# A change to a kernel

A Trainium2 kernel in raw Bass. Each change is traced through the code before it is run; then its result is given, and at the end why.

## The inputs

From the reference program:

~~~python
kernel_name = 'mk_recurrent_d2_jaxref_r8_3c6b36'
~~~

The reference program's inputs, by name, type and shape:

~~~text
L0_attn_x: float32 [4, 512, 256]
L0_attn_W_q: float32 [256, 256]
L0_attn_W_kv: float32 [256, 256]
L0_attn_W_o: float32 [256, 256]
L0_ffn_router_w: float32 [64, 256]
L0_ffn_w_gate: float32 [64, 256, 96]
L0_ffn_w_up: float32 [64, 256, 96]
L0_ffn_w_down: float32 [64, 96, 256]
L1_attn_norm_w: float32 [256]
L1_attn_wq: float32 [2048, 256]
L1_attn_wk: float32 [2048, 256]
L1_attn_wv: float32 [2048, 256]
L1_attn_wo: float32 [256, 2048]
L1_attn_qA: float32 [16, 256]
L1_attn_qB: float32 [2048, 16]
L1_attn_kA: float32 [16, 256]
L1_attn_kB: float32 [2048, 16]
L1_attn_vA: float32 [16, 256]
L1_attn_vB: float32 [2048, 16]
L1_attn_oA: float32 [16, 2048]
L1_attn_oB: float32 [256, 16]
L1_ffn_gate_w: float32 [16, 256]
L1_ffn_sgate_w: float32 [1, 256]
L1_ffn_w13: float32 [16, 352, 256]
L1_ffn_w2: float32 [16, 256, 176]
L1_ffn_shared_gate_up_w: float32 [1408, 256]
L1_ffn_shared_down_w: float32 [256, 704]
~~~

## The kernel

This version passes the check below. Parts that the changes do not touch are left out, as marked.

~~~python
from contextlib import ExitStack
import concourse.bass as bass
import numpy as np
from concourse import mybir
F32 = mybir.dt.float32
BF16 = mybir.dt.bfloat16
U32 = mybir.dt.uint32
I32 = mybir.dt.int32
ALU = mybir.AluOpType
ACT = mybir.ActivationFunctionType
AX = mybir.AxisListType
P = 128
T = 2048
NB, SEQ, D = 4, 512, 256
NT = T // P
TPB = SEQ // P
DC = D // P
LN_EPS = 1e-5
H0, HD0 = 16, 16
E0, K0, CAP, F0 = 64, 8, 64, 96
# ... lines 21 to 23 left out
H1, DH, RANK, WIN = 16, 128, 16, 64
GH = 4
NG = H1 // GH
SCALE = DH ** -0.5
RMS_EPS = 1e-6
E1, K1, F1, FS = 16, 4, 176, 704
FC = -(-FS // P)
# ... lines 31 to 33 left out
def constants():
# ... lines 35 to 53 left out
    theta = (1.0 / 10000.0 ** (np.arange(DH // 2, dtype=np.float32) / np.float32(DH // 2))).astype(np.float32)
# ... lines 55 to 62 left out
def build(nc, io, dbg):
    ctx = ExitStack()
    with ctx:
        def sb(name, shape, dt=F32):
            return ctx.enter_context(nc.sbuf_tensor(name, shape, dt))
        def sem(name):
            return ctx.enter_context(nc.semaphore(name))
        def dram(name, shape, dt=F32):
            return nc.dram_tensor(name, shape, dt, kind="ExternalOutput" if name in dbg else "Internal").ap()
        xn_d = dram("xn_d", (T, D))
        y0_d = dram("y0_d", (SLOTS, D))
        wqk_d = dram("wqk_d", (NG, P, 2, DC, 512))
# ... lines 75 to 97 left out
        wv_sb = sb("wv_sb", [P, DC, H1 * DH])
        wo_sb = sb("wo_sb", [P, H1, D])
        dest = sb("dest", [P, NT, K0], U32)
        w8 = sb("w8", [P, NT, K0])
        pos8 = sb("pos8", [P, NT, K0])
        zsum = sb("zsum", [P, NT])
        rz = sb("rz", [P, NT])
        idx0 = sb("idx0", [P, PAIRS], U32)
        dest1 = sb("dest1", [P, NT, K1], U32)
        w4 = sb("w4", [P, NT, K1])
        gate1 = sb("gate1", [P, NT])
        idx1 = sb("idx1", [P, XT], U32)
        etab = sb("etab", [1, XT], I32)
        ARENA = 127 * 256
        arena = sb("arena", [P, ARENA])
        class Region:
            def __init__(self):
                self.at = 0
            def take(self, parts, *shape, dt=F32):
                n = int(np.prod(shape))
                words = n if dt in (F32, U32, I32) else (n + 1) // 2
                a = arena[0:parts, self.at:self.at + words]
                self.at += words
                assert self.at <= ARENA, self.at
                if dt is not F32:
                    a = a.bitcast(dt)
                if len(shape) == 2:
                    a = a.rearrange("p (a b) -> p a b", a=shape[0])
                if len(shape) == 3:
                    a = a.rearrange("p (a b c) -> p a b c", a=shape[0], b=shape[1])
                if len(shape) == 4:
                    a = a.rearrange("p (a b c d) -> p a b c d", a=shape[0], b=shape[1], c=shape[2])
                return a
        ps = [ctx.enter_context(nc.psum_tensor(f"ps{k}", [P, 512], F32)) for k in range(8)]
        turn = {e: sem(f"turn_{e}") for e in ("pe", "act", "dve", "pool", "sp")}
        stage = sem("stage")
        STAGES = [0]
        def rest(eng, name):
            eng.sem_inc(turn[name], 1)
        def stage_end(eng, k):
            eng.drain().then_inc(stage, 1)
            eng.wait_ge(stage, 5 * (k + 1))
        CR = 2
        def done(eng, s, t, per=1, cr=CR):
            eng.wait_ge(s, (t + 1 + cr) * per)
        def free(eng, s, t, per=1, cr=CR):
            eng.wait_ge(s, (t + 1) * per)
        AHEAD = 4
        LORA_ORDER = (2, 0, 1)
        def upto(eng, s, k):
            eng.wait_ge(s, k + 1 + AHEAD)
        names = {}
        def loop_sem(name, by, per=1, cr=CR):
            s = sem(name)
            names.setdefault(by, []).append((s, per * cr))
            return s
        class Landed:
            def __init__(self, name, n=1, buffers=2):
                self.s = [loop_sem(f"{name}{u}", "sp", 16 * n, 1) for u in range(buffers)]
                self.n, self.buffers = n, buffers
            def done(self, eng, t, u):
                eng.wait_ge(self.s[u], 16 * self.n // self.buffers * (t - u) + 32 * self.n)
            def free(self, eng, t, u):
                eng.wait_ge(self.s[u], 16 * self.n // self.buffers * (t - u) + 16 * self.n)
        consts_in, w0_in, wvo_in, wqk_in, lora_in, w0_mm = (
            sem(n) for n in ("consts_in", "w0_in", "wvo_in", "wqk_in", "lora_in", "w0_mm"))
        lora_mm, lora_add, lora_scaled, wqk_out = (sem(n) for n in ("lora_mm", "lora_add", "lora_scaled", "wqk_out"))
        x_in = sem("x_in")
        var_ready, std_ready, stats_ready = sem("var_ready"), sem("std_ready"), sem("stats_ready")
# ... lines 167 to 175 left out
        nrm_sq = sem("nrm_sq")
        chosen0, counted0, exp0_in, exp0_done, table0_in, table0_mm = (
            sem(n) for n in ("chosen0", "counted0", "exp0_in", "exp0_done", "table0_in", "table0_mm"))
# ... lines 179 to 181 left out
        y_ready = loop_sem("y_ready", "pool", 1, AHEAD)
        yT_ps = loop_sem("yT_ps", "pe", 1, AHEAD)
        yT_rd = loop_sem("yT_rd", "act", 1, AHEAD)
        s0_ps = loop_sem("s0_ps", "pe", 1, AHEAD)
        s0_rd = loop_sem("s0_rd", "act", 1, AHEAD)
        ic_ready = loop_sem("ic_ready", "pool", 1, AHEAD)
        xg_in = [sem(f"xg_in{u}") for u in range(4)]
        we_in = Landed("we_in", 3, 4)
        xgT_ps = loop_sem("xgT_ps", "pe", 1, AHEAD)
        xgT_rd = loop_sem("xgT_rd", "act", 1, AHEAD)
        gu_ps = loop_sem("gu_ps", "pe", 1, AHEAD)
        sg_ready = loop_sem("sg_ready", "act", 1, AHEAD)
        hm_ready = loop_sem("hm_ready", "dve", 1, AHEAD)
# ... lines 195 to 205 stand in the diff
        xn2_ready = loop_sem("xn2_ready", "act")
        xn2_kept = loop_sem("xn2_kept", "dve")
        xn2_out = Landed("xn2_out")
        tr5_ps = loop_sem("tr5_ps", "pe")
        tr5_rd = loop_sem("tr5_rd", "act")
        tr5_out = Landed("tr5_out", 2)
        lg5_ps = loop_sem("lg5_ps", "pe")
        lg5_rd = loop_sem("lg5_rd", "dve")
        chosen, counted, ranked, exp5_in, exp5_done, table_in, table_mm = (
            sem(n) for n in ("chosen", "counted", "ranked", "exp5_in", "exp5_done", "table_in", "table_mm"))
        tabs_in = sem("tabs_in")
        h_in = Landed("h_in", 2)
        proj_mm = loop_sem("proj_mm", "pe", 1, AHEAD)
# ... lines 219 to 235 left out
        w13_in = sem("w13_in")
        ic7_ready = loop_sem("ic7_ready", "pool", 1, AHEAD)
        xs_in = [sem(f"xs_in{u}") for u in range(4)]
# ... lines 239 to 248 left out
        y1_kept = sem("y1_kept")
        shared_in = sem("shared_in")
        xb_in = [sem(f"xb_in{u}") for u in range(2)]
# ... lines 252 to 258 left out
        yr_in = [sem(f"yr_in{u}") for u in range(2)]
# ... lines 260 to 263 left out
        NC0 = NT * K0
# ... lines 265 to 268 left out
        mxA0 = R1.take(P, NT, K0)
        idA0 = R1.take(P, NC0)
        exA0 = lgA0
        ex8 = R1.take(P, NT, K0)
# ... lines 273 to 280 left out
        ohe = R1.take(P, NT, K0, E0, dt=BF16)
        at_prod = R1.at
        prod = R1.take(P, NT, K0, E0)
# ... lines 284 to 294 left out
        R1.at = at_ohe
        tab_rhs = R1.take(P, NC0, 2 * PAIRS, dt=BF16)
        R1.at = at_prod
        ohlo = R1.take(P, NC0, P, dt=BF16)
        R1.at = at_prod
        assert R1.at <= at_ohhi
        R1.at = at_ohhi
        mk0 = R1.take(P, NT, E0, dt=BF16)
        R1.at = at_prod
        ohs = [R1.take(P, NT, K0 // 2, E0, dt=BF16), R1.take(P, NT, K0 // 4, E0, dt=BF16)]
        R1.at = at_s2
        xn = R1.take(P, 2, D)
        xnT = R1.take(P, 2, DC, P)
        sq = R1.take(P, 2, 2 * D)
        assert R1.at <= at_w
        R1.at = at_ohe
        lg = R1.take(P, 2, E0)
        mx = R1.take(P, 2, 8)
        mi = R1.take(P, 2, 8, dt=U32)
        w0_raw = R1.take(P, 3, DC, D)
        fwd = R1.take(P, DC, D)
# ... lines 316 to 323 stand in the diff
        ic3 = R3.take(P, 4, 1, dt=U32)
        xg = R3.take(P, 4, D)
        xgT = R3.take(P, 4, DC, P)
        sg0 = R3.take(F0, 4, P)
        hm0 = R3.take(F0, 4, P)
        y0 = R3.take(P, 4, D)
# ... lines 330 to 337 stand in the diff
        tr5 = R5.take(P, 2, 2, DC, P)
        lg5 = R5.take(P, 2, E1 + 1)
        mx5 = R5.take(P, 2, 8)
        mi5 = R5.take(P, 2, 8, dt=U32)
        lgA = R5.take(P, NT, E1 + 1)
        mxA = R5.take(P, NT, K1)
        idA = R5.take(P, NT, K1)
        end_of_4 = R5.at
        R5.at = 0
        exA = R5.take(P, NT, E1)
        zA = R5.take(P, NT)
        sgA = R5.take(P, NT)
        ohA = R5.take(P, NT, K1, E1, dt=BF16)
        mkA = R5.take(P, NT, E1, dt=BF16)
        cnt = [R5.take(P, NT, E1) for _ in range(3)]
        rank = R5.take(P, NT, E1)
        ntl_i = R5.take(P, E1, dt=I32)
        ntl = [R5.take(P, E1) for _ in range(3)]
        prodA = R5.take(P, NT, K1, E1)
        dstA = R5.take(P, NT * K1)
        tileA = R5.take(P, NT * K1)
        dstI = R5.take(P, NT * K1, dt=I32)
        loA = R5.take(P, NT * K1, dt=I32)
        hiA = R5.take(P, NT * K1, dt=I32)
        ohhiA = R5.take(P, NT * K1, XT, dt=BF16)
        tab5 = R5.take(P, NT * K1, 2 * XT, dt=BF16)
# ... lines 364 to 372 stand in the diff
        qr = R6.take(P, 2, SEQ)
        kr = R6.take(P, 2, WIN + SEQ)
        vv = [R6.take(P, TPB, GH * DH) for _ in range(2)]
        sm = R6.take(P, TPB, KW)
        mn = R6.take(P, TPB)
        pp = [R6.take(P, TPB, 2 * P) for _ in range(2)]
        rs = R6.take(P, TPB)
        ri = R6.take(P, TPB)
        pT = R6.take(P, 2, 2 * KW)
        oT = [R6.take(P, GH, SEQ) for _ in range(2)]
        R6_gap = R6.at
        R6.at = max(R6.at, end_of_4)
        R6_tail = R6.at
# ... lines 386 to 394 left out
        R7.at = max(R7.at, R6_gap)
# ... lines 396 to 398 left out
        assert R7.at <= R6_tail
# ... lines 400 to 409 left out
        mix1 = wo_flat[:, 4 * D:6 * D].rearrange("p (u d) -> p u d", u=2)
        h1T = wo_flat[:, 8 * D:10 * D].rearrange("p (u n) -> p u n", u=2)
        g1 = wo_flat[:, 10 * D:12 * D].rearrange("p (u d) -> p u d", u=2)
        fin = wo_flat[:, 6 * D:8 * D].rearrange("p (u d) -> p u d", u=2)
        ic7 = sb("ic7", [P, 4], U32)
        ic8 = sb("ic8", [P, 2, K1], U32)
        sg1 = sb("sg1", [P, 2, F1])
        h1 = sb("h1", [P, 2, F1])
        block = ctx.enter_context(nc.Block())
        NPAIR = NB * NG // 2
        def by_pairs(eng, body):
            with eng.Fori(0, NPAIR - 1) as i:
                body(i, False)
# ... lines 423 to 441 stand in the diff
                body(2 * i + 1, 1)
                body(2 * i + 2, 0)
            body(NT - 1, 1, last=True)
        def flat(a):
            return a.rearrange("p a b -> p (a b)")
        def row(a):
            return a.rearrange("p a b -> p (a b)")
        def credit(eng, name):
            for s, n in names.get(name, []):
                eng.sem_inc(s, n)
        def pipelined(front, back, eng):
            front(0, 0)
            with eng.Fori(0, NT // 2 - 1) as i:
# ... lines 455 to 462 left out
        def _(sp):
            credit(sp, "sp")
            sp.dma_start(x_sb[:, :, :], io["x"].rearrange("(n p) d -> p n d", p=P)).then_inc(x_in, 16)
            for k, name in enumerate(("wq0", "wkv0", "wo0T")):
                sp.dma_start(w0_raw[:, k], io[name].rearrange("(c p) n -> p c n", p=P)).then_inc(w0_in, 16)
            sp.dma_start(fwd, io["fwd"].rearrange("(c p) n -> p c n", p=P)).then_inc(w0_in, 16)
            sp.dma_start(back, io["back"].rearrange("(c p) n -> p c n", p=P)).then_inc(w0_in, 16)
            for t, name in ((ident, "ident"), (tri, "tri"), (iota, "iota"), (pid, "pid"), (tile_id, "tile_id"), (norm_w, "norm_w")):
                sp.dma_start(t[:, :], io[name]).then_inc(consts_in, 16)
            sp.dma_start(rtT[:, :, :], io["rtT"].rearrange("(c p) n -> p c n", p=P)).then_inc(consts_in, 16)
            sp.dma_start(gtT[:, :, :], io["gtT"].rearrange("(c p) n -> p c n", p=P)).then_inc(consts_in, 16)
            sp.dma_start(wv_sb[:, :, :], io["wvT"].rearrange("(c p) n -> p c n", p=P)).then_inc(wvo_in, 16)
            sp.dma_start(wo_sb[:, :, :], io["woT"].rearrange("(h p) n -> p h n", p=P)).then_inc(wvo_in, 16)
            stage_end(sp, 0)
            with sp.Fori(0, NT // 2) as i:
                for u in range(2):
                    t = 2 * i + u
                    done(sp, xn_ready, t)
                    sp.dma_start(xn_d[bass.ds(t * P, P), :], xn[:, u]).then_inc(xn_stored.s[u], 16)
            for u in range(2):
                xn_stored.done(sp, NT - 2 + u, u)
            stage_end(sp, 1)
            def load_experts(j, u):
                upto(sp, y0_ps, j - 4)
                for g, name in ((0, "w_gate"), (1, "w_up")):
                    sp.dma_start(wgu_e[:, u, 4 * g:4 * g + 4, :],
                                 io[name][bass.ds(2 * j, 2)].rearrange("e (c p) f -> p (e c) f", p=P)).then_inc(we_in.s[u], 16)
                sp.dma_start(wd_e[:, u], io["w_down"][bass.ds(2 * j, 2)].rearrange("e f d -> f e d")).then_inc(we_in.s[u], 16)
            def store_outputs(j, u):
                upto(sp, y0_rd, j)
                sp.dma_start(y0_d[bass.ds(j * P, P), :], y0[:, u]).then_inc(y0_out.s[u], 16)
            for j in range(3):
                load_experts(j, j)
            stage_end(sp, 2)
            with sp.Fori(0, PAIRS // 4 - 1) as i:
                for k in range(4):
                    load_experts(4 * i + k + 3, (k + 3) % 4)
                    store_outputs(4 * i + k, k)
            for k in range(4):
                if k == 0:
                    load_experts(PAIRS - 1, 3)
# ... lines 504 to 511 stand in the diff
            for u in range(4):
                y0_out.done(sp, PAIRS - 4 + u, u)
            stage_end(sp, 3)
            for dst, name in ((cos, "cos"), (sin, "sin"), (mask0, "mask_first"), (mask1, "mask")):
                sp.dma_start(dst, io[name]).then_inc(tabs_in, 16)
            with sp.Fori(0, NT // 2) as i:
                for u in range(2):
                    t = 2 * i + u
                    done(sp, xn2_ready, t)
                    sp.dma_start(xn2_d[bass.ds(t * P, P), :], xn2[:, u]).then_inc(xn2_out.s[u], 16)
                    done(sp, tr5_rd, t)
                    sp.dma_start(hT_d[bass.ds(t, 1)].rearrange("a p c n -> p (a c) n"), tr5[:, u, 0]).then_inc(tr5_out.s[u], 16)
                    sp.dma_start(xT_d[bass.ds(t, 1)].rearrange("a p c n -> p (a c) n"), tr5[:, u, 1]).then_inc(tr5_out.s[u], 16)
            for u in range(2):
                xn2_out.done(sp, NT - 2 + u, u)
                tr5_out.done(sp, NT - 2 + u, u)
            def load_group(n, g, b, gg):
                sp.dma_start(wqk[gg], wqk_d[bass.ds(g, 1)].rearrange("a p s c n -> p (a s) c n")).then_inc(h_in.s[gg], 16)
                sp.dma_start(hT[gg], hT_d[bass.ds(b * TPB, TPB)].rearrange("n p c t -> p n c t")).then_inc(h_in.s[gg], 16)
            sp.wait_ge(wqk_out, 16 * 8)
# ... lines 532 to 538 left out
            sp.dma_start(sgw, io["sguT"].rearrange("(c p) f -> p c f", p=P)).then_inc(shared_in, 16)
            sp.dma_start(sdw[:, 0:FC - 1], io["sdT"][0:(FC - 1) * P, :].rearrange("(c p) d -> p c d", p=P)).then_inc(shared_in, 16)
            sp.dma_start(sdw[0:FS - (FC - 1) * P, FC - 1], io["sdT"][(FC - 1) * P:FS, :]).then_inc(shared_in, 16)
            with sp.Fori(1, NPAIR) as i:
# ... lines 543 to 546 left out
            sp.dma_start(w13, io["w13T"].rearrange("(c p) e f -> p c e f", p=P)).then_inc(w13_in, 16)
            sp.dma_start(w2a, io["w2T"][:, 0:P, :].rearrange("e f d -> f e d")).then_inc(w13_in, 16)
            sp.dma_start(w2b, io["w2T"][:, P:F1, :].rearrange("e f d -> f e d")).then_inc(w13_in, 16)
            upto(sp, xb_used, 0)
            load_batch(2)
            with sp.Fori(0, XT // 4) as i:
# ... lines 553 to 556 left out
            for u in range(4):
                y1_out.done(sp, XT - 4 + u, u)
            sp.sem_inc(y1_kept, 1)
            def store_out(t, u):
                done(sp, fin_ready, t)
                sp.dma_start(io["out"][bass.ds(t * P, P), :], fin[:, u]).then_inc(out_done.s[u], 16)
# ... lines 563 to 566 left out
            with sp.Fori(TPB // 2, NT // 2) as i:
                for u in range(2):
                    store_out(2 * i + u, u)
            for u in range(2):
                out_done.done(sp, NT - 2 + u, u)
        @block.tensor
        def _(pe):
# ... lines 574 to 586 left out
            def front(t, u):
                done(pe, xn_ready, t)
                free(pe, xnT_rd, t)
# ... lines 590 to 592 left out
            def back_(t, u):
                done(pe, xnT_rd, t)
                free(pe, lg_rd, t)
                for c in range(DC):
                    pe.matmul(ps[4 + u][:, 0:E0], xnT[:, u, c], rtT[:, c, :], start=(c == 0), stop=(c == DC - 1))
                free(pe, qkv_rd, t)
# ... lines 599 to 640 left out
            with pe.Fori(1, NB - 1) as b:
# ... lines 642 to 654 left out
            def expert_up(j, u):
                we_in.done(pe, j, u)
# ... lines 657 to 680 left out
            with pe.Fori(0, PAIRS // 4 - 1) as i:
                for k in range(4):
                    experts(i, k, False)
            for k in range(4):
                experts(PAIRS // 4 - 1, k, True)
            stage_end(pe, 3)
            def follow(t, u):
                done(pe, xn2_ready, t)
                free(pe, tr5_rd, t)
                for k, a in ((0, hh2), (1, xn2)):
                    for c in range(DC):
                        last = pe.transpose(ps[u][:, (2 * k + c) * P:(2 * k + c + 1) * P], a[:, u, c * P:(c + 1) * P], ident[:, :])
                last.then_inc(tr5_ps, 1)
                done(pe, tr5_rd, t)
                free(pe, lg5_rd, t)
# ... lines 696 to 717 stand in the diff
            pe.wait_ge(table_in, 1)
            pe.wait_ge(tab_tiles, 1)
            for n in range(NT * K1):
                last = pe.matmul(ps[6][:, 0:2 * XT], ohloA[:, n], tab5[:, n], start=(n == 0), stop=(n == NT * K1 - 1))
            last.then_inc(table_mm, 1)
            stage_end(pe, 4)
            def project(h, gg, hh):
                for s in range(2):
                    upto(pe, swap_rd, 2 * h + s - 2)
                    for c in range(DC):
                        last = pe.matmul(ps[s][:, :], wqk[gg][:, s, c, hh * DH:(hh + 1) * DH], hT[gg][:, :, c, :],
                                         start=(c == 0), stop=(c == DC - 1))
                    last.then_inc(proj_mm, 1)
            def values(n, g, gg, q):
                if q == 0:
                    h_in.done(pe, n, gg)
# ... lines 734 to 757 left out
            def attend(h, n, gg, hh):
# ... lines 759 to 761 left out
                for q in range(TPB):
# ... lines 763 to 765 left out
                    last = pe.matmul(ps[7][:, q * P:(q + 1) * P], vv[gg][:, q, hh * DH:(hh + 1) * DH], pT[:, q // 2, at + WIN:at + KW],
                                     start=True, stop=(q == 0), skip_group_check=True)
                    if q:
                        last = pe.matmul(ps[7][:, q * P:q * P + WIN], vv[gg][:, q - 1, hh * DH:(hh + 1) * DH],
# ... lines 770 to 782 left out
            h_in.done(pe, 0, 0)
# ... lines 784 to 806 left out
            def shared_up(b, c):
                n, rows = FC * b + c, min(P, FS - c * P)
                upto(pe, hs_ready, n - 2)
                for g in range(2):
                    for d in range(DC):
                        last = pe.matmul(ps[2 * (c % 2) + g][0:rows, :], sgw[:, d, g * FS + c * P:g * FS + c * P + rows],
# ... lines 813 to 815 left out
            def shared_down(b, k, after_routed):
# ... lines 817 to 821 left out
                for c in range(FC):
                    rows = min(P, FS - c * P)
                    last = pe.matmul(ps[4 + k][:, 0:D], hsT[0:rows, c, k * P:(k + 1) * P], sdw[0:rows, c], start=(c == 0), stop=(c == FC - 1))
                last.then_inc(ys_ps, 1)
            def shared(b, after_routed):
# ... lines 827 to 831 left out
                for k in range(TPB):
                    shared_down(b, k, after_routed)
                    if k == 0:
                        pe.sem_inc(xb_used, 1)
# ... lines 836 to 883 left out
            with pe.Fori(0, XT // 4 - 1) as i:
# ... lines 885 to 892 left out
        def _(act):
# ... lines 894 to 897 left out
            def normed(t, u):
                free(act, xnT_ps, t)
                xn_stored.free(act, t, u)
                nc.scalar.activation(xn[:, u], row(x_sb[:, bass.ds(t, 1), :]), ACT.Identity,
                                     bias=nmr[:, bass.ds(t, 1)], scale=rstd[:, bass.ds(t, 1)]).then_inc(xn_ready, 1)
            def turned(t, u):
                done(act, xnT_ps, t)
                free(act, qkv_ps, t)
                nc.scalar.activation(flat(xnT[:, u]), ps[u][:, 0:D], ACT.Copy).then_inc(xnT_rd, 1)
            def qkv_out(t, u):
                done(act, qkv_ps, t)
                nc.scalar.activation(row(qkv[:, bass.ds(t, 1), :]), ps[2 + u][:, :], ACT.Copy).then_inc(qkv_rd, 1)
# ... lines 910 to 913 left out
            with act.Fori(0, NT // 2 - 2) as i:
# ... lines 915 to 925 left out
            done(act, ss_ready, NT - 1)
            nc.scalar.activation(flat(ss), flat(ss), ACT.Sqrt).then_inc(nrm_sq, 1)
            stage_end(act, 1)
            def sum_out(t, u):
                upto(act, cum_ps, t)
                upto(act, y_ready, t - 2)
                nc.scalar.activation(cs[:, u], ps[u][:, 0:D], ACT.Copy).then_inc(cum_rd, 1)
            def spectral(b, last_batch):
                for tt in range(TPB):
# ... lines 935 to 937 left out
                    nc.scalar.activation(flat(yT[:, u]), ps[2 + u][:, 0:D], ACT.Copy).then_inc(yT_rd, 1)
# ... lines 939 to 941 left out
                    nc.scalar.activation(row(s_sb[:, bass.ds(t, 1), :]), ps[4 + u][:, 0:D], ACT.Copy).then_inc(s0_rd, 1)
# ... lines 943 to 949 left out
            with act.Fori(1, NB - 1) as b:
# ... lines 951 to 953 left out
            def rows_out(j, u):
                upto(act, xgT_ps, j)
                upto(act, gu_ps, j - 4)
                nc.scalar.activation(flat(xgT[:, u]), ps[u % 2][:, 0:D], ACT.Copy).then_inc(xgT_rd, 1)
# ... lines 958 to 960 left out
                nc.scalar.activation(sg0[:, u], ps[2 + u % 2][0:F0, 0:P], ACT.Silu).then_inc(sg_ready, 1)
            def experts(i, k, last_pairs):
                j = 4 * i + k
                if not (last_pairs and k >= 2):
                    rows_out(j + 2, (k + 2) % 4)
                if not (last_pairs and k == 3):
                    gate_out(j + 1, (k + 1) % 4)
            rows_out(0, 0)
            rows_out(1, 1)
            gate_out(0, 0)
            with act.Fori(0, PAIRS // 4 - 1) as i:
                for k in range(4):
                    experts(i, k, False)
# ... lines 974 to 1005 stand in the diff
                xn2_out.free(act, t, u)
                nc.scalar.activation(xn2[:, u], row(x_sb[:, bass.ds(t, 1), :]), ACT.Identity,
                                     bias=nmr[:, bass.ds(t, 1)], scale=rstd[:, bass.ds(t, 1)])
                act.drain()
                nc.scalar.activation(hh2[:, u], xn2[:, u], ACT.Copy, scale=rms[:, bass.ds(t, 1)]).then_inc(xn2_ready, 1)
                done(act, tr5_ps, t)
# ... lines 1012 to 1018 stand in the diff
            nc.scalar.activation(sgA, lgA[:, :, E1], ACT.Exp, scale=-1.0)
            act.drain().then_inc(exp5_done, 1)
            stage_end(act, 4)
            def swap(h):
                for s in range(2):
                    k = 2 * h + s
                    upto(act, cos_rd, k)
                    upto(act, rope_done, k - 2)
                    nc.scalar.activation(qk_s[0:64, s], ps[s][64:P, :], ACT.Copy)
                    nc.scalar.activation(qk_s[64:P, s], ps[s][0:64, :], ACT.Copy).then_inc(swap_rd, 1)
            def value_out(n, gg, q):
                upto(act, v_ps, n * TPB + q)
                nc.scalar.activation(vv[gg][:, q], ps[2][:, :], ACT.Copy).then_inc(v_rd, 1)
            def exponentials(h, u):
# ... lines 1033 to 1035 left out
                for q in range(TPB):
                    nc.scalar.activation(pp[u][:, q, P - WIN:2 * P], sm[:, q], ACT.Exp, bias=mn[:, q:q + 1], scale=-1.0,
# ... lines 1038 to 1055 left out
            def evacuate(dst, src):
                nc.scalar.activation(dst, src, ACT.Copy)
            def shared_gate(b, c):
                n, rows = FC * b + c, min(P, FS - c * P)
                upto(act, gus_ps, n)
                upto(act, hs_ready, n - 2)
                nc.scalar.activation(sgs[0:rows, c % 2], ps[2 * (c % 2)][0:rows, :], ACT.Silu).then_inc(sgs_ready, 1)
            for c in range(FC):
                shared_gate(0, c)
            def rows_out(j, u):
                upto(act, xsT_ps, j)
                upto(act, gu1_ps, j - 4)
                nc.scalar.activation(flat(xsT[:, u]), ps[u % 2][:, 0:D], ACT.Copy).then_inc(xsT_rd, 1)
# ... lines 1069 to 1072 left out
            def h_out(s_in, s_free, s_out, j, u):
                upto(act, s_in, j)
                upto(act, s_free, j - 2)
                nc.scalar.activation(h1T[:, u, 0:P], ps[4 + u][:, 0:P], ACT.Copy)
                nc.scalar.activation(h1T[0:F1 - P, u, P:2 * P], ps[4 + u][0:F1 - P, P:2 * P], ACT.Copy)
# ... lines 1078 to 1088 left out
            with act.Fori(0, XT // 4 - 1) as i:
# ... lines 1090 to 1093 left out
            def out_gate(t, u):
                done(act, sum_done, t)
                free(act, fin_ready, t)
# ... lines 1097 to 1109 left out
        def _(dve):
# ... lines 1111 to 1135 left out
            with dve.Fori(0, NT) as t:
                nc.vector.bn_stats(row(stat6[:, bass.ds(t, 1), :]), row(x_sb[:, bass.ds(t, 1), :]))
            statistics(slice(0, NT), 1)
            stage_end(dve, 0)
            def front(t, u):
                done(dve, qkv_ps, t)
# ... lines 1142 to 1149 left out
                nc.vector.tensor_copy(idA0[:, bass.ds(t * K0, K0)], mi[:, u])
            def back_(t, u):
                done(dve, sq_ready, t)
# ... lines 1153 to 1169 left out
            nc.vector.tensor_tensor(ex8, mxA0, mxA0[:, :, 0:1].to_broadcast([P, NT, K0]), ALU.subtract)
            nc.vector.tensor_copy(tileA0.rearrange("p (n k) -> p n k", k=K0), tile_id[:, :].unsqueeze(2).to_broadcast([P, NT, K0]))
            dve.drain().then_inc(exp0_in, 1)
            dve.wait_ge(counted0, 1)
            for k in range(K0):
                for half in range(2):
                    at = slice(half * NT // 2, (half + 1) * NT // 2)
# ... lines 1177 to 1203 left out
            nc.vector.tensor_tensor(ex8, ex8, rz[:, :].unsqueeze(2).to_broadcast([P, NT, K0]), ALU.mult)
# ... lines 1205 to 1210 left out
            nc.vector.tensor_scalar(w8[:, :, :], pos8[:, :, :], float(CAP), None, ALU.is_lt)
            dve.drain()
            nc.vector.tensor_tensor(ex8, ex8, rz[:, :].unsqueeze(2).to_broadcast([P, NT, K0]), ALU.mult)
            dve.drain()
            nc.vector.tensor_tensor(w8[:, :, :], w8[:, :, :], ex8, ALU.mult)
# ... lines 1216 to 1223 left out
                nc.vector.tensor_tensor(hm0[:, u], ps[2 + u % 2][0:F0, P:2 * P], sg0[:, u], ALU.mult).then_inc(hm_ready, 1)
            def experts(i, k, last_pairs):
                j = 4 * i + k
                if not (last_pairs and k == 3):
                    h_product(j + 1, (k + 1) % 4)
                upto(dve, y0_ps, j)
                y0_out.free(dve, j, k)
                nc.vector.tensor_copy(y0[:, k], ps[4 + k % 2][:, 0:D]).then_inc(y0_rd, 1)
            h_product(0, 0)
            with dve.Fori(0, PAIRS // 4 - 1) as i:
                for k in range(4):
                    experts(i, k, False)
            for k in range(4):
# ... lines 1237 to 1251 stand in the diff
                dve.drain()
# ... lines 1253 to 1271 stand in the diff
                nc.vector.reciprocal(rms[:, at], var[:, at])
                dve.drain()
                nc.vector.tensor_tensor(tmpb[:, at], tmpb[:, at], rms[:, at], ALU.mult)
                dve.drain()
                nc.vector.tensor_scalar(tmpb[:, at], tmpb[:, at], RMS_EPS, None, ALU.add)
                dve.drain().then_inc(var_ready, 1)
                dve.wait_ge(std_ready, 2 * g + 3)
                nc.vector.reciprocal(rms[:, at], tmpb[:, at])
                dve.drain().then_inc(stats_ready, 1)
            def follow(t, u):
                done(dve, xn2_ready, t)
                nc.vector.tensor_copy(row(s_sb[:, bass.ds(t, 1), :]), xn2[:, u]).then_inc(xn2_kept, 1)
                done(dve, lg5_ps, t)
                nc.vector.tensor_copy(lg5[:, u], ps[2 + u][:, 0:E1 + 1]).then_inc(lg5_rd, 1)
                dve.drain()
                nc.vector.max(mx5[:, u], lg5[:, u, 0:E1])
                nc.vector.tensor_copy(row(lgA[:, bass.ds(t, 1), :]), lg5[:, u])
                dve.drain()
                nc.vector.max_index(mi5[:, u], mx5[:, u], lg5[:, u, 0:E1])
# ... lines 1291 to 1297 stand in the diff
            nc.vector.tensor_tensor(w4[:, :, :], mxA, mxA[:, :, 0:1].to_broadcast([P, NT, K1]), ALU.subtract)
            dve.drain().then_inc(exp5_in, 1)
            for n in range(0, NT, 4):
                nc.vector.tensor_tensor(ohA[:, n:n + 4].rearrange("p n k e -> p (n k) e"),
                                        iota_bf[:, 0:E1].unsqueeze(1).to_broadcast([P, 4 * K1, E1]),
                                        flat(idA[:, n:n + 4]).unsqueeze(2).to_broadcast([P, 4 * K1, E1]), ALU.is_equal)
            dve.drain()
            nc.vector.tensor_tensor(mkA, ohA[:, :, 0], ohA[:, :, 1], ALU.add)
            nc.vector.tensor_tensor(rank, ohA[:, :, 2], ohA[:, :, 3], ALU.add)
            dve.drain()
            nc.vector.tensor_tensor(mkA, mkA, rank, ALU.add)
            dve.drain().then_inc(chosen, 1)
            dve.wait_ge(counted, 1)
# ... lines 1311 to 1387 left out
            def masked(h):
# ... lines 1389 to 1391 left out
                for q in range(TPB):
                    mask = mask0 if q == 0 else mask1
                    nc.vector.tensor_tensor_reduce(out=sm[:, q], in0=ps[3 + q // 2][:, (q % 2) * KW:(q % 2 + 1) * KW], in1=mask,
                                                   scale=-SCALE, scalar=3e38, op0=ALU.add, op1=ALU.min,
# ... lines 1396 to 1440 left out
            def shared_product(b, c):
                n, rows = FC * b + c, min(P, FS - c * P)
                upto(dve, sgs_ready, n)
                upto(dve, ys_ps, TPB * b - 1)
                nc.vector.tensor_tensor(hsT[0:rows, c], sgs[0:rows, c % 2], ps[2 * (c % 2) + 1][0:rows, :], ALU.mult).then_inc(hs_ready, 1)
# ... lines 1446 to 1454 left out
            def routed(i, k, last_tiles):
# ... lines 1456 to 1459 left out
                y1_out.free(dve, j, k)
                nc.vector.tensor_copy(y1s[:, k], ps[6 + k % 2][:, 0:D]).then_inc(y1_rd, 1)
            product(sg1_ready, h1T_ps, h1_ready, 0, 0)
            with dve.Fori(0, XT // 4 - 1) as i:
# ... lines 1464 to 1467 left out
            def sum_up(t, k):
                u = k % 2
                dve.wait_ge(yr_in[u], 16 * K1 // 2 * (t - u) + 16 * K1)
                free(dve, g1_ready, t)
# ... lines 1472 to 1480 left out
            def result(t, k):
                u = k % 2
                done(dve, g1_ready, t)
                out_done.free(dve, t, u)
# ... lines 1485 to 1508 left out
        def _(pool):
            credit(pool, "pool")
            stage_end(pool, 0)
            with pool.Fori(0, NT // 2) as i:
                for u in range(2):
                    t = 2 * i + u
                    done(pool, qkv_rd, t)
                    free(pool, ss_ready, t)
# ... lines 1517 to 1542 left out
            with pool.Fori(0, NT // 2 - 1) as i:
                for u in range(2):
                    normalise(2 * i + u + 2, u)
                    products(2 * i + u, u)
            for u in range(2):
                products(NT - 2 + u, u)
            stage_end(pool, 2)
            with pool.Fori(0, PAIRS // 4) as i:
                for u in range(4):
                    j = 4 * i + u
                    upto(pool, xgT_ps, j - 4)
                    rest(pool, "pool")
                    nc.gpsimd.tensor_copy(ic3[:, u], idx0[:, bass.ds(j, 1)]).then_inc(ic_ready, 1)
                    upto(pool, ic_ready, j)
                    rest(pool, "pool")
# ... lines 1558 to 1571 stand in the diff
                                                bounds_check=SLOTS - 1, oob_is_err=False).then_inc(yg_in[u], 16)
            pool.wait_ge(ohhi_ready, 1)
            nc.gpsimd.tensor_tensor(tab5[:, :, XT:2 * XT], ohhiA, tileA.unsqueeze(2).to_broadcast([P, NT * K1, XT]), ALU.mult)\
                .then_inc(tab_tiles, 1)
            stage_end(pool, 4)
            pool.wait_ge(tabs_in, 64)
            def sine(h):
                for s in range(2):
                    upto(pool, swap_rd, 2 * h + s)
                    rest(pool, "pool")
                    nc.gpsimd.tensor_tensor(qk_s[:, s], qk_s[:, s], sin, ALU.mult).then_inc(sin_done, 1)
            def normalized(h, u):
                upto(pool, rs_done, h)
# ... lines 1585 to 1599 left out
            with pool.Fori(0, XT // 4) as i:
# ... lines 1601 to 1609 left out
            with pool.Fori(0, NT // 2) as i:
                for u in range(2):
                    t = 2 * i + u
                    free(pool, sum_done, t)
                    rest(pool, "pool")
                    nc.gpsimd.tensor_copy(ic8[:, u], row(dest1[:, bass.ds(t, 1), :])).then_inc(ic8_ready, 1)
                    done(pool, ic8_ready, t)
# ... lines 1617 to 1620 left out
def kernel(**inputs):
# ... lines 1622 to 1639 left out
    io = {k: nc.dram_tensor(f"in_{k}", v.shape, F32, kind="ExternalInput").ap() for k, v in laid.items()}
    io["out"] = nc.dram_tensor("out", (T, D), F32, kind="ExternalOutput").ap()
    build(nc, io, DEBUG)
    r = run_bass_kernel_spmd(nc, [{f"in_{k}": v for k, v in laid.items()}], core_ids=[0])
    return r.results[0]["out"].reshape(NB, SEQ, D)
~~~

## The check

Each version is built for the chip and then run in the instruction-level simulator with its race detector on. The run must end, and the outputs must be finite and agree with the reference within bounds. A version can fail by a data race, a semaphore race, a deadlock, NaN or inf, wrong values, a read of memory that it has not written, or a refusal by the build. The simulator fills memory that was never written with NaN and refuses most reads of bytes that still belong to an earlier tile.

## Change 1, to the kernel above

~~~diff
--- before.py
+++ after.py
@@ -195,11 +195,12 @@
         y0_ps = loop_sem("y0_ps", "pe", 1, AHEAD)
         y0_rd = loop_sem("y0_rd", "dve", 1, AHEAD)
         y0_out = Landed("y0_out", 1, 4)
-        ic4_ready = loop_sem("ic4_ready", "pool")
-        yg_in = [sem(f"yg_in{u}") for u in range(2)]
+        ic4_ready = loop_sem("ic4_ready", "pool", 1, AHEAD)
+        yg_in = [sem(f"yg_in{u}") for u in range(4)]
         zeroed = sem("zeroed")
         mix_begun = loop_sem("mix_begun", "act")
         mix_done = loop_sem("mix_done", "dve")
+        yg_used = loop_sem("yg_used", "dve", 1, AHEAD)
         g_ready = loop_sem("g_ready", "act")
         x1_done = loop_sem("x1_done", "dve")
         ohhi_ready, tab_tiles = sem("ohhi_ready"), sem("tab_tiles")
@@ -316,8 +317,8 @@
         back = R1.take(P, DC, D)
         R3 = Region()
         wqk_raw = R3.take(P, 2, DC, H1 * DH)
-        lora_a = R3.take(RANK, 3, D)
-        lora_b = R3.take(RANK, 3, H1 * DH)
+        lora_a = R3.take(2 * 32 + RANK, D)
+        lora_b = R3.take(2 * 32 + RANK, H1 * DH)
         lora_oa = R3.take(RANK, H1 * DH)
         lora_ob = R3.take(RANK, D)
         at_end_w = R3.at
@@ -330,8 +331,8 @@
         assert R3.at <= at_w
         R5 = Region()
         R5.at = at_end_w
-        ic4 = R5.take(P, 2 * K0, 1, dt=U32)
-        yg = R5.take(P, 2, K0, D)
+        ic4 = R5.take(P, 4 * K0, 1, dt=U32)
+        yg = R5.take(P, 4, K0, D)
         mix = R5.take(P, 2, D)
         xn2 = R5.take(P, 2, D)
         hh2 = R5.take(P, 2, D)
@@ -364,9 +365,8 @@
         tab5f = R5.take(P, XT)
         etmp = R5.take(1, XT, E1)
         etf = R5.take(1, XT)
-        assert R5.at <= at_end_w
-        R5.at = at_end_w + 2 * K0
         ohloA = R5.take(P, NT * K1, P, dt=BF16)
+        assert R5.at <= at_end_w + 4 * K0 + 4 * K0 * D
         R6 = Region()
         qk_c = R6.take(P, 2, SEQ)
         qk_s = R6.take(P, 2, SEQ)
@@ -423,19 +423,17 @@
             body(NPAIR - 1, True)
         SUM_AFTER = ((None, None, 0, 1), (2, 3, 4, 5))
         GT = 4
-        def by_groups(eng, begin, finish, between, follow):
-            for g in range(NT // GT + 1):
-                with eng.Fori(0, GT // 2) as i:
-                    for u in range(2):
-                        t = GT * g + 2 * i + u
-                        if g < NT // GT:
-                            begin(t, u)
-                        if g:
-                            follow(t - GT, u)
-                        if g < NT // GT:
-                            finish(t, u)
-                if g < NT // GT:
-                    between(g)
+        def by_groups(begin, finish, low_rank, between, follow):
+            for t in range(NT):
+                begin(t)
+                if t >= GT:
+                    follow(t - GT, t % 2)
+                finish(t, t % 2)
+                low_rank(t)
+                if t % GT == GT - 1:
+                    between(t // GT)
+            for t in range(NT - GT, NT):
+                follow(t, t % 2)
         def over_tiles(eng, body):
             body(0, 0, first=True)
             with eng.Fori(0, NT // 2 - 1) as i:
@@ -504,8 +502,8 @@
                     sp.dma_start(lora_oa, io["oA"]).then_inc(lora_in, 16)
                     sp.dma_start(lora_ob, io["oBT"]).then_inc(lora_in, 16)
                     for j, (an, bn) in ((2, ("vA", "vBT")), (0, ("qA", "qBT")), (1, ("kA", "kBT"))):
-                        sp.dma_start(lora_a[:, j], io[an]).then_inc(lora_in, 16)
-                        sp.dma_start(lora_b[:, j], io[bn]).then_inc(lora_in, 16)
+                        sp.dma_start(lora_a[32 * j:32 * j + RANK, :], io[an]).then_inc(lora_in, 16)
+                        sp.dma_start(lora_b[32 * j:32 * j + RANK, :], io[bn]).then_inc(lora_in, 16)
                     for j, wn in enumerate(("wqT", "wkT")):
                         sp.dma_start(wqk_raw[:, j], io[wn].rearrange("(c p) n -> p c n", p=P)).then_inc(wqk_in, 16)
                 store_outputs(PAIRS - 4 + k, k)
@@ -696,22 +694,23 @@
                 for c in range(DC):
                     last = pe.matmul(ps[2 + u][:, 0:E1 + 1], tr5[:, u, 1, c], gtT[:, c, :], start=(c == 0), stop=(c == DC - 1))
                 last.then_inc(lg5_ps, 1)
-            def low_rank(g):
-                if g == 0:
+            def low_rank(t):
+                if t == 0:
                     pe.wait_ge(lora_in, 16 * 8)
-                for n in range(8 * g, 8 * g + 8):
+                for n in (2 * t, 2 * t + 1):
                     if n >= 4:
                         pe.wait_ge(lora_add, n - 3)
-                    if g == 0:
+                    if n < 8:
                         for k in range(2):
                             last = pe.matmul(ps[4 + n % 4][:, k * D:(k + 1) * D], lora_oa[:, (2 * n + k) * P:(2 * n + k + 1) * P],
                                              lora_ob, start=True, stop=True)
                         last.then_inc(lora_mm, 1)
                     else:
-                        j, m, q = LORA_ORDER[g - 1], n // 4 % 2, n % 4
-                        pe.matmul(ps[4 + n % 4][:, :], lora_a[:, j, m * P:(m + 1) * P], lora_b[:, j, q * 512:(q + 1) * 512],
+                        j, m, q = LORA_ORDER[n // 8 - 1], n // 4 % 2, n % 4
+                        rows = slice(32 * j, 32 * j + RANK)
+                        pe.matmul(ps[4 + n % 4][:, :], lora_a[rows, m * P:(m + 1) * P], lora_b[rows, q * 512:(q + 1) * 512],
                                   start=True, stop=True).then_inc(lora_mm, 1)
-            by_groups(pe, lambda t, u: None, lambda t, u: None, low_rank, follow)
+            by_groups(lambda t: None, lambda t, u: None, low_rank, lambda g: None, follow)
             pe.wait_ge(chosen, 1)
             pe.matmul(ps[4][:, 0:NT * E1], tri_bf[:, :], flat(mkA), start=True, stop=True)
             pe.matmul(ps[5][:, 0:NT * E1], ones_bf[:, :], flat(mkA), start=True, stop=True).then_inc(counted, 1)
@@ -974,32 +973,33 @@
             for k in range(4):
                 experts(PAIRS // 4 - 1, k, True)
             stage_end(act, 3)
-            def begin(t, u):
-                act.wait_ge(yg_in[u], 16 * K0 // 2 * (t - u) + 16 * K0)
+            def begin(t):
+                act.wait_ge(yg_in[t % 4], 16 * K0 * (t // 4 + 1))
                 free(act, x1_done, t)
-                nc.scalar.activation(mix[:, u], yg[:, u, 0], ACT.Copy, scale=w8[:, bass.ds(t, 1), 0:1].rearrange("p a b -> p (a b)"))\
-                    .then_inc(mix_begun, 1)
+                nc.scalar.activation(mix[:, t % 2], yg[:, t % 4, 0], ACT.Copy, scale=w8[:, t, 0:1]).then_inc(mix_begun, 1)
             def finish(t, u):
                 done(act, mix_done, t)
                 nc.scalar.activation(mix[:, u], mix[:, u], ACT.Silu).then_inc(g_ready, 1)
-            def between(g):
-                if g:
-                    j = LORA_ORDER[g - 1]
-                    for n in range(8 * g, 8 * g + 8):
-                        m, q = n // 4 % 2, n % 4
+            def norm_weight(t):
+                for n in (2 * t - 2, 2 * t - 1):
+                    if n >= 8:
+                        j, m, q = LORA_ORDER[n // 8 - 1], n // 4 % 2, n % 4
                         act.wait_ge(lora_add, n + 1)
                         a = (wqk_raw[:, j, m] if j < 2 else wv_sb[:, m, :])[:, q * 512:(q + 1) * 512]
                         nc.scalar.activation(a, a, ACT.Copy, scale=norm_w[:, m:m + 1]).then_inc(lora_scaled, 1)
-                    if j < 2:
-                        act.wait_ge(lora_scaled, 8 * g)
-                        for k in range(NG):
-                            act.dma_start(wqk_d[k, :, j], wqk_raw[:, j, :, k * 512:(k + 1) * 512]).then_inc(wqk_out, 16)
+                if 2 * t in (24, 32):
+                    act.wait_ge(lora_scaled, 2 * t - 8)
+                    for k in range(NG):
+                        act.dma_start(wqk_d[k, :, j], wqk_raw[:, j, :, k * 512:(k + 1) * 512]).then_inc(wqk_out, 16)
+            def between(g):
                 at = slice(GT * g, GT * g + GT)
                 act.wait_ge(var_ready, 2 * g + 2)
                 nc.scalar.activation(tmpa[:, at], var[:, at], ACT.Sqrt).then_inc(std_ready, 1)
                 act.wait_ge(var_ready, 2 * g + 3)
                 nc.scalar.activation(tmpb[:, at], tmpb[:, at], ACT.Sqrt).then_inc(std_ready, 1)
                 act.wait_ge(stats_ready, g + 1)
+                if g == NT // GT - 1:
+                    norm_weight(NT)
             def follow(t, u):
                 free(act, tr5_ps, t)
                 free(act, xn2_kept, t)
@@ -1012,7 +1012,7 @@
                 tr5_out.free(act, t, u)
                 free(act, lg5_ps, t)
                 nc.scalar.activation(tr5[:, u].rearrange("p a b c -> p (a b c)"), ps[u][:, :], ACT.Copy).then_inc(tr5_rd, 1)
-            by_groups(act, begin, finish, between, follow)
+            by_groups(begin, finish, norm_weight, between, follow)
             act.wait_ge(exp5_in, 1)
             nc.scalar.activation(flat(exA), flat(exA), ACT.Exp)
             nc.scalar.activation(flat(w4[:, :, :]), flat(w4[:, :, :]), ACT.Exp)
@@ -1237,15 +1237,15 @@
                 experts(PAIRS // 4 - 1, k, True)
             stage_end(dve, 3)
             nc.vector.memset(yg, 0.0).then_inc(zeroed, 1)
-            def begin(t, u):
+            def begin(t):
                 done(dve, mix_begun, t)
                 for k in range(1, K0):
-                    last = nc.vector.scalar_tensor_tensor(mix[:, u], yg[:, u, k],
-                                                          w8[:, bass.ds(t, 1), k:k + 1].rearrange("p a b -> p (a b)"), mix[:, u],
+                    last = nc.vector.scalar_tensor_tensor(mix[:, t % 2], yg[:, t % 4, k], w8[:, t, k:k + 1], mix[:, t % 2],
                                                           ALU.mult, ALU.add)
                     if k < K0 - 1:
                         dve.drain()
                 last.then_inc(mix_done, 1)
+                dve.sem_inc(yg_used, 1)
             def finish(t, u):
                 done(dve, g_ready, t)
                 nc.vector.tensor_tensor(mix[:, u], mix[:, u], row(s_sb[:, bass.ds(t, 1), :]), ALU.mult)
@@ -1253,19 +1253,20 @@
                 nc.vector.tensor_tensor(row(x_sb[:, bass.ds(t, 1), :]), row(x_sb[:, bass.ds(t, 1), :]), mix[:, u], ALU.add)
                 dve.drain()
                 nc.vector.bn_stats(row(stat6[:, bass.ds(t, 1), :]), row(x_sb[:, bass.ds(t, 1), :])).then_inc(x1_done, 1)
-            def between(g):
-                if g == 0:
+            def low_rank(t):
+                if t == 0:
                     dve.wait_ge(wvo_in, 32)
-                if g == 2:
+                if t == NT // 2:
                     dve.wait_ge(wqk_in, 32)
-                for n in range(8 * g, 8 * g + 8):
+                for n in (2 * t, 2 * t + 1):
                     dve.wait_ge(lora_mm, n + 1)
-                    if g == 0:
+                    if n < 8:
                         a = flat(wo_sb[:, 2 * n:2 * n + 2, :])
                     else:
-                        j, m, q = LORA_ORDER[g - 1], n // 4 % 2, n % 4
+                        j, m, q = LORA_ORDER[n // 8 - 1], n // 4 % 2, n % 4
                         a = (wqk_raw[:, j, m] if j < 2 else wv_sb[:, m, :])[:, q * 512:(q + 1) * 512]
                     nc.vector.scalar_tensor_tensor(a, ps[4 + n % 4][:, :], 1.0 / RANK, a, ALU.mult, ALU.add).then_inc(lora_add, 1)
+            def between(g):
                 at = slice(GT * g, GT * g + GT)
                 statistics(at, 2 * g + 2)
                 nc.vector.tensor_scalar(tmpb[:, at], var[:, at], LN_EPS, None, ALU.subtract)
@@ -1291,7 +1292,7 @@
                 nc.vector.tensor_copy(row(mxA[:, bass.ds(t, 1), :]), mx5[:, u, 0:K1])
                 dve.drain()
                 nc.vector.tensor_copy(row(idA[:, bass.ds(t, 1), :]), mi5[:, u, 0:K1])
-            by_groups(dve, begin, finish, between, follow)
+            by_groups(begin, finish, low_rank, between, follow)
             dve.wait_ge(wqk_out, 16 * 8)
             dve.drain()
             nc.vector.tensor_tensor(exA, lgA[:, :, 0:E1], mxA[:, :, 0:1].to_broadcast([P, NT, E1]), ALU.subtract)
@@ -1558,14 +1559,14 @@
                     pool.indirect_dma_start(xg[:, u], None, xn_d, bass.IndirectOffsetOnAxis(ap=ic3[:, u], axis=0)).then_inc(xg_in[u], 16)
             stage_end(pool, 3)
             pool.wait_ge(zeroed, 1)
-            with pool.Fori(0, NT // 2) as i:
-                for u in range(2):
-                    t = 2 * i + u
-                    free(pool, mix_done, t)
+            with pool.Fori(0, NT // 4) as i:
+                for u in range(4):
+                    t = 4 * i + u
+                    upto(pool, yg_used, t - 4)
                     rest(pool, "pool")
                     nc.gpsimd.tensor_copy(ic4[:, u * K0:(u + 1) * K0].rearrange("p a b -> p (a b)"),
                                           row(dest[:, bass.ds(t, 1), :])).then_inc(ic4_ready, 1)
-                    done(pool, ic4_ready, t)
+                    upto(pool, ic4_ready, t)
                     rest(pool, "pool")
                     for k in range(K0):
                         pool.indirect_dma_start(yg[:, u, k], None, y0_d, bass.IndirectOffsetOnAxis(ap=ic4[:, u * K0 + k], axis=0),
~~~

### Trace

1. Inventory, in diff order.
- Semaphores: `ic4_ready` moves to credit 4, `yg_in` becomes four, and `yg_used` is new (dve, credit 4).
- R3: `lora_a` and `lora_b` become 80 partitions by D and by H1*DH.
- R5: `ic4` and `yg` go to four slots. `ohloA` now follows `etf`, with a new assert.
- `by_groups` is unrolled in Python with `low_rank` per tile. The lora DMAs target partitions 32*j.
- PE `low_rank(t)` does n = 2t, 2t+1 on ps[4..7].
- Act: `begin`, `norm_weight` and `between`. Dve: `begin` with `dve.sem_inc(yg_used, 1)`, and `low_rank`.
- Pool: the gather loop goes by four, gated by `yg_used`.

2. Space.
- The R3 head is 8192 + 256 + 2048 + 2048 + 256 = 12800 words, so at_end_w drops from 17408 to 12800.
- `ic3` through `y0` add 4100, giving 16900, lower than before against `at_w`.
- R5 from 12800 takes ic4 32, yg 8192, then 3026 more, ending at 24050 against 24546 before.
- The second R5 pass, with XT near 80 (its definition is left out), is about 12480 words, then `ohloA` 4096, so about 16576. The limit is 12800 + 32 + 8192 = 21024, so the new assert holds.
- `R7.at <= R6_tail` depends on takes that are left out; it cannot be formed.

3. Does the `ohloA` overlay hit live `yg` or `lora` bytes? Dve reaches the second pass after all 16 `begin` bodies, `wait_ge(wqk_out, 16 * 8)` and `dve.drain()`. PE reads of lora are covered because dve waited `lora_mm` up to 32. Act reads of yg slot k=0 are covered by `mix_begun`. These lines close it.

4. Are the partition offsets legal? Rows are 0:16, 32:48 and 64:80, the same for stationary and moving operands. The Trainium skill (TensorE) puts row tiles at starts 0/32/64/96, so they match. Different row tiles of one tiling mode must not write one PSUM bank and quadrant together. n and n+4 share a bank, and `pe.wait_ge(lora_add, n - 3)` separates them through dve's read. Transposes use ps[0..1] and lg5 ps[2..3]. No collision there.

5. `lora_in`: oa, ob and six DMAs give 8*16 = 128, which equals `16 * 8`. All lora bytes read were written under these names.

6. `norm_weight` counts.
- At t=5, n=8,9 wait `lora_add` 9 and 10, which dve posts in `low_rank(4)`.
- At t=12, n=22,23 give j=0, and `lora_scaled` must reach 16; n=8..23 is sixteen increments.
- At t=16, called from `between(3)`, n=30,31 give j=1 and 24 is needed; n=8..31 is 24.
- `j` is bound at both DMA points. The DMAs total eight, matching `wqk_out` 128.

7. Deadlock in the new order?
- At t=0, act `begin` waits `yg_in[0]` >= 128; dve then mixes, act does silu, dve finishes. PE `low_rank(0)` posts 1 and 2, and dve adds.
- At t=3 dve runs `low_rank(3)`, then `between(0)`; act meets it there.
- At t=4 the `follow(0)` bodies exchange `xn2_ready`, `tr5_ps`, `tr5_rd` and `lg5_ps`, all in the t=4 body on each engine.
- PE n=9 waits `lora_add` 6, posted in dve `low_rank(2)`.
- At t=15 act waits std/stats before `norm_weight(16)`, whose `lora_add` 32 dve posts before its `between(3)`. No cycle.

8. `yg_in` counting. Slot t%4 receives 8 DMAs of 16 per tile; the wait is 128*(t//4+1). For t=4 it is 256, and for t=15 it is 512. The next filling of a slot starts only after `yg_used`, which follows act's wait through `mix_begun`. No foreign increment can fill a wait.

9. Pool gating. `upto(pool, yg_used, t - 4)` waits for t-4+1+4 = t+1. Credit 4 lets t=0..3 through; t=4 needs 5, so one `sem_inc` from dve tile 0. `upto(pool, ic4_ready, t)` waits t+5, matching credit 4 plus t+1 copies. Reuse of `ic4` follows the landed gathers through `yg_in`, act and dve.

10. Does `yg_used` prove the reads of slot t%4 are finished? Dve `begin` runs k=1..7. After k=1..6 it executes `dve.drain()`. The k=7 instruction reads `yg[:, t % 4, 7]` and carries only `last.then_inc(mix_done, 1)`. Directly after it stands `dve.sem_inc(yg_used, 1)`, with no drain and no wait. The Trainium skill (PSUM, engine versus sequencer instructions) states that a sequencer-only instruction, semaphore ops included, waits only for earlier instructions to be dispatched. An increment on a trailing one is not a completion signal.

11. Is something else between pool and that read? Before, pool used `free(pool, mix_done, t)`, an increment attached to the last product itself. That wait is gone. For t=4, pool's waits are `yg_used`, its own `ic4_ready` and `zeroed`. Tile 0's `yg_used` covers k=1..6 by drain, and k=0 through `mix_begun`, but not k=7. Pool then copies `ic4` and issues eight gathers; the one for k=7 writes `yg[:, 0, 7]`. Issue distance makes an actual overlap unlikely, but no semaphore orders the two. The same pair arises for t=4..15.

12. Does the kernel treat dve program order as completion? It drains between dependent products and uses `eng.drain().then_inc(stage, 1)`. The printed `sp.sem_inc(y1_kept, 1)` comes after `y1_out.done` waits, so that increment needs no completion of its own. The new one does.

13. Remaining places. `mix[:, t % 2]` reuse waits `free(act, x1_done, t)`, that is tile t-2. `w8[:, t, k:k+1]` is [P,1] fp32 and legal. The memset of the larger `yg` precedes gathers through `zeroed`. The scaled weights are read only after `lora_add`. These hold.

14. Weighing: space, counts and engine order hold on the printed lines. The open place is the k=7 read of `yg` against the gather for tile t+4, ordered only by an undrained sequencer increment. A detector that goes by ordering rather than timing should report this as a data race on `yg`. The doubt is whether its model gives `sem_inc` the completion of the preceding dve instruction.

Verdict before the run: it fails with a data race (chance of passing: 35 in 100).

### Result

The version failed with a data race.

~~~text
RaceCondition: Single-core race (core 0)
WRITE(arena) without proper synchronization with prior op READ(arena) which is DVE instruction #262, but this WRITE is only synchronized with DVE instructions through #261. The current op is SDMA packets on SWDGE queue 0 (qPoolDynamic) engines 0,1,2,3,4,5,6,7,8,9,10,11,12,13,14,15 (#71 on engine 0).
Prior Instruction I-4969 : DVE TensorScalarPtr out=[dt.float32@arena_set+21024:[[32512, 128], [1, 256]]] in=[dt.float32@arena_set+14624:[[32512, 128], [1, 256]], dt.float32@w8_set+7:[[128, 128], [1, 1]], dt.float32@arena_set+21024:[[32512, 128], [1, 256]]] op0=AluOpType.mult reverse0=False op1=AluOpType.add reverse1=False apply_transpose=False is_tensor_scalar_addr=False is_scalar_tensor_tensor=True is_tensor_tensor_scan=False negate_second_output=False  update:S[mix_done]++1
Current Instruction I-7145 :  PL DMACopy out=[dt.float32@arena_set+14624:[[32512, 128], [1, 256]]] in=[dt.float32@y0_d_set:[[256, 4096], [1, 256]], dt.uint32@arena_set+12807:[[32512, 128], [1, 1]], R[Pool_val_4095_7143]] queue=qPoolDynamic mode=Copy oob_is_err=False cce_op=AluOpType.bypass single_packet=False ant_dge_precooked=False  update:S[yg_in0]+=16
~~~

## Trying a fix

Step 10 found it: READ #262 at arena+14624 (12832 + 7*256) is tile 0's `yg[:, 0, 7]`; tile 4's gather WRITE is ordered only through #261, because `dve.sem_inc(yg_used, 1)` does not await completion. A completing drain must carry it, keeping four slots.

~~~diff
--- before.py
+++ after.py
@@ -1246,5 +1246,5 @@
                         dve.drain()
                 last.then_inc(mix_done, 1)
-                dve.sem_inc(yg_used, 1)
+                dve.drain().then_inc(yg_used, 1)
             def finish(t, u):
                 done(dve, g_ready, t)
~~~

The drain waits for the k=7 product, and dve has already waited on `mix_begun` for act's k=0 read, so `yg_used` now covers all eight reads of a slot before pool refills it. The counts stay credit 4 plus one per tile, and `mix_done` still comes from the product. A drain waits on no other engine, so no cycle is added. The remaining risk is a later fault, in the moved `lora` rows or `ohloA`, that this race hid. Chance of passing: 88 in 100.

The patched version passed the check.

The run confirms that completing tile t's k=7 read before `yg_used` removes the race and that no later fault shows; the patched version was not run on a chip. It cures the fault and keeps the four slots and their separate semaphore. It adds one drain on dve per tile. The words "must carry it" above are too strict: a wait by pool on tile t-4's count of `mix_done`, whose increment the k=7 product carries, would order the read too.

## Why change 1 failed

The PSUM page of the Trainium skill decides the case: a sequencer-only increment waits for earlier instructions to be dispatched, not completed. Before the change, pool waited on `free(pool, mix_done, t)`, whose increment is attached to the k=7 product itself.

By that page the order is also missing on a chip. The copy and the gathers in between do not supply it; whether an overwrite happens there was not run.

The trace in hindsight. The verdict was right, and steps 10 and 11 decided it. The result settles the doubt in step 14: the detector does not give `sem_inc` the completion of the preceding DVE instruction. Step 7 misnames a wait: in `between(3)` act waits `var_ready` and `stats_ready` and itself posts `std_ready`. Step 2 guessed XT near 80 and left `R7.at <= R6_tail` open, because the definition of XT and the R7 takes are left out; the patched version passed with both asserts in place.

To carry over. When a buffer-release signal moves from an increment attached to the last reading instruction to a separate `sem_inc`, check that a drain carries the increment, or that a drain or a wait for that read's completion stands between the two.
